# A change to a kernel

A Trainium2 kernel in Tile for eight cores. Each change is traced through the code before it is run; then its result is given, and at the end why.

## The inputs

From the reference program:

~~~python
kernel_name = 'mk_decoder_postln_d1_seqx_r8_2a934d'
~~~

The reference program's inputs, by name, type and shape, before any split over the cores:

~~~text
x: bfloat16 [2, 256, 512]
ctx_4096: bfloat16 [2, 512, 512]
L0_attn_Wq: bfloat16 [512, 512]
L0_attn_bq: bfloat16 [512]
L0_attn_Wk: bfloat16 [512, 512]
L0_attn_bk: bfloat16 [512]
L0_attn_Wv: bfloat16 [512, 512]
L0_attn_bv: bfloat16 [512]
L0_attn_Wo: bfloat16 [512, 512]
L0_attn_bo: bfloat16 [512]
L0_xattn_Wq_w: bfloat16 [512, 512]
L0_xattn_Wq_b: bfloat16 [512]
L0_xattn_Wk_w: bfloat16 [512, 512]
L0_xattn_Wk_b: bfloat16 [512]
L0_xattn_fn_w: bfloat16 [512]
L0_xattn_qn_w: bfloat16 [512]
L0_xattn_kn_w: bfloat16 [512]
L0_ffn_w_gate: bfloat16 [256, 512]
L0_ffn_s_wgate: bfloat16 [256]
L0_ffn_w_up: bfloat16 [256, 512]
L0_ffn_s_wup: bfloat16 [256]
L0_ffn_w_down: bfloat16 [512, 256]
L0_ffn_s_wdown: bfloat16 [512]
L0_ffn_inv_gate: bfloat16 [512]
L0_ffn_inv_up: bfloat16 [512]
L0_ffn_inv_inter: bfloat16 [256]
~~~

## The kernel

This version passes the check below.

~~~python
from concourse import mybir, bass, dve_ops
from concourse.libnrt import PhysicalAddress, logical_to_physical_core_id, get_dma_mask_from_physical
from concourse.kernels.custom_comms.operand import DstId, remote_transfer
ACT = mybir.ActivationFunctionType
OP = mybir.AluOpType
AX = mybir.AxisListType
BF = mybir.dt.bfloat16
F32 = mybir.dt.float32
H = mybir.dt.float16
G4 = ("core_b", "hbm")
THR = 64.0 ** 2
POOL = [mybir.EngineType.Pool]
def input_shard_spec():
    a = ("core_a",)
    return {
        "x": (a, None, None),
        "ctx_4096": (a, None, None),
        "L0_attn_Wq": (G4, None), "L0_attn_bq": (G4,),
        "L0_attn_Wk": (G4, None), "L0_attn_bk": (G4,),
        "L0_attn_Wv": (G4, None), "L0_attn_bv": (G4,),
    }
def kernel(tc, ins, outs):
    nc = tc.nc
    i = {k.replace("L0_", ""): v for k, v in ins.items()}
    with tc.sbuf_pool(name="sb", bufs=1) as sb, tc.psum_pool(name="ps", bufs=7) as ps, tc.manual_schedule():
        body(tc, nc, i, outs[0], sb, ps)
def body(tc, nc, i, out, sb, ps):
    PE, V, A, P, S = nc.tensor, nc.vector, nc.scalar, nc.gpsimd, nc.sync
    def T(shape, dt, name):
        return sb.tile(shape, dt, name=name)
    def bank(shape, dt, name):
        return ps.tile(shape, dt, name=name, tag="bank")
    def mm(o, l, r, a=False, z=False, pos=None):
        kw = {} if pos is None else {"tile_position": pos}
        PE.matmul(o, lhsT=l, rhs=r, start=a, stop=z, skip_group_check=True, **kw)
    def load(eng, name, shape, src, dt=BF):
        t = T(shape, dt, name)
        eng.dma_start(out=t[:], in_=src)
        return t
    def row(k):
        return i[k][:].unsqueeze(0)
    def tiles(k, n=128):
        return i[k].rearrange("(k p) d -> p k d", p=n)
    xt = T([128, 2, 512], BF, "xt")
    xv = i["x"][0].rearrange("(k p) d -> p k d", p=128)
    S.dma_start(out=xt[:, 0, :], in_=xv[:, 0, :])
    A.dma_start(out=xt[:, 1, :], in_=xv[:, 1, :])
    wq = load(S, "wq", [128, 512], i["attn_Wq"][:, :])
    A.preload_act_table_set("natural_log_exp_and_others")
    g = A.partition_id() % 4
    wk = load(S, "wk", [128, 512], i["attn_Wk"][:, :])
    wv = load(S, "wv", [128, 512], i["attn_Wv"][:, :])
    fnB = load(S, "fnB", [128, 512], row("xattn_fn_w").to_broadcast([128, 512]))
    co = load(A, "co", [128, 512], i["ctx_4096"][0][bass.ds(g * 128, 128), :])
    wk2 = load(S, "wk2", [128, 4, 512], tiles("xattn_Wk_w"))
    bkB = load(S, "bkB", [128, 512], row("xattn_Wk_b").to_broadcast([128, 512]))
    gs = S.partition_id() % 4
    xob = T([65, 512], BF, "xob")
    S.dma_start(out=xob[0:64, :], in_=i["x"][0][bass.ds(gs * 64, 64), :])
    S.dma_start(out=xob[64:65, :], in_=row("attn_bo"))
    wo = load(S, "wo", [128, 4, 512], tiles("attn_Wo"))
    wq2 = load(S, "wq2", [128, 4, 512], tiles("xattn_Wq_w"))
    bqB = load(S, "bqB", [128, 512], row("xattn_Wq_b").to_broadcast([128, 512]))
    cx = load(S, "cx", [128, 4, 512], i["ctx_4096"][0].rearrange("(k p) d -> p k d", p=128))
    wg = T([128, 2, 512], BF, "wg")
    wu = T([128, 2, 512], BF, "wu")
    wd = T([128, 4, 256], BF, "wd")
    invB = T([128, 2, 256], BF, "invB")
    iiB = T([128, 128], BF, "iiB")
    def late_loads():
        S.dma_start(out=wg[:], in_=tiles("ffn_w_gate"))
        S.dma_start(out=wu[:], in_=tiles("ffn_w_up"))
        for h in range(2):
            hs = slice(64 * h, 64 * h + 64)
            for n, k in enumerate(["ffn_inv_gate", "ffn_inv_up"]):
                S.dma_start(out=invB[hs, n, :], in_=row(k)[:, 256 * h:256 * h + 256].to_broadcast([64, 256]))
        S.dma_start(out=wd[:], in_=tiles("ffn_w_down"))
        for h in range(2):
            hs = slice(64 * h, 64 * h + 64)
            S.dma_start(out=iiB[hs, :], in_=row("ffn_inv_inter")[:, 128 * h:128 * h + 128].to_broadcast([64, 128]))
    idf = T([128, 128], F32, "idf")
    P.memset(idf[:], 0.0)
    P.affine_select(out=idf[:], in_=idf[:], pattern=[[-1, 128]], compare_op=OP.not_equal, fill=1.0, base=0, channel_multiplier=1)
    cm = T([128, 128], BF, "cm")
    P.memset(cm[:], 0.0)
    P.affine_select(out=cm[:], in_=cm[:], pattern=[[1, 128]], compare_op=OP.is_ge, fill=-1e30, base=0, channel_multiplier=-1)
    bqa = load(P, "bqa", [128, 1], i["attn_bq"][:].unsqueeze(1))
    bvB = load(P, "bvB", [128, 128], row("attn_bv").to_broadcast([128, 128]))
    vr = T([20, 128], BF, "vr")
    for n, k in enumerate(["xattn_fn_w", "xattn_qn_w", "xattn_kn_w", "ffn_s_wdown"]):
        P.dma_start(out=vr[4 * n:4 * n + 4, :], in_=i[k][:].rearrange("(c p) -> c p", p=128))
    warm = T([128, 512], BF, "warm")
    V.memset(warm[:], 0.0)
    onesh = T([128, 64], H, "onesh")
    V.memset(onesh[:], 1.0)
    idb = T([128, 128], BF, "idb")
    V.tensor_copy(out=idb[:], in_=idf[:])
    idh = T([128, 128], H, "idh")
    V.tensor_copy(out=idh[:], in_=idf[:])
    onesc = T([128, 1], H, "onesc")
    V.memset(onesc[:], 1.0)
    meanc = T([128, 1], BF, "meanc")
    V.memset(meanc[:], 1.0 / 512)
    onesp = T([128, 2, 32], H, "onesp")
    V.memset(onesp[:], 0.0)
    V.memset(onesp[:, 0, 0:16], 1.0)
    V.memset(onesp[:, 1, 16:32], 1.0)
    vpad = T([128, 2, 4, 2, 32], H, "vpad")
    V.memset(vpad[:], 0.0)
    eps6 = T([128, 1], F32, "eps6")
    V.memset(eps6[:], 1e-6)
    xi = T([128, 129], F32, "xi")
    V.memset(xi[:, 128:129], 127e-8)
    xs = T([128, 2, 257], F32, "xs")
    V.memset(xs[:, :, 256:257], 127e-8)
    lne6 = T([128, 1], F32, "lne6")
    V.memset(lne6[:], -13.815510557964274)
    eps5 = T([128, 1], F32, "eps5")
    V.memset(eps5[:], 1e-5)
    rb = T([128, 1], F32, "rb")
    V.memset(rb[:], 1536.0)
    one1 = T([128, 1], F32, "one1")
    V.memset(one1[:], 1.0)
    fm = T([128, 4, 2], H, "fm")
    V.memset(fm[:], 1.0)
    hm = T([128, 2], F32, "hm")
    idj = idf[:].rearrange("p (j e) -> p j e", j=4)
    V.tensor_reduce(out=hm[:, 0:1], in_=idj[:, :, 0:16], axis=AX.XY, op=OP.add)
    V.tensor_reduce(out=hm[:, 1:2], in_=idj[:, :, 16:32], axis=AX.XY, op=OP.add)
    bonf = T([128, 8], F32, "bonf")
    V.tensor_reduce(out=bonf[:], in_=idf[:].rearrange("p (h e) -> p h e", h=8), axis=AX.X, op=OP.add)
    V.tensor_scalar(out=hm[:], in0=hm[:], scalar1=0.25, scalar2=None, op0=OP.mult)
    evs = [T([128, 512], BF, f"ev{b}") for b in range(4)]
    for t in evs:
        V.memset(t[:].bitcast(F32), 0.0)
    KT = T([128, 4, 512], H, "KT")
    aT = T([128, 4, 64], H, "aT")
    R4 = T([128, 4, 3], F32, "R4")
    fin = T([128, 256], BF, "fin")
    idx = T([65, 64], BF, "idx")
    P.tensor_copy(out=idx[0:64, :], in_=idf[0:64, 0:64])
    P.memset(idx[64:65, :], 1.0)
    cof = T([128, 512], H, "cof")
    P.tensor_tensor(out=cof[:], in0=co[:], in1=fnB[:], op=OP.mult)
    for n, k in enumerate(["ffn_s_wgate", "ffn_s_wup"]):
        P.dma_start(out=vr[16 + 2 * n:18 + 2 * n, :], in_=i[k][:].rearrange("(c p) -> c p", p=128))
    with tc.collective(replica_groups=[list(range(8))], shared_outs=[KT[:], aT[:], R4[:], *[t[:] for t in evs]], sems=7) as cc:
        bones = T([128, 8], BF, "bones")
        busyb = ps.tile([128, 512], F32, name="busyb", bufs=1)
        def busy(n, cols=512):
            for _ in range(n):
                mm(busyb[:, 0:cols], warm[:, 0:128], warm[:, 0:cols], True, True)
        def trb(srcs, dt=BF):
            p = srcs[0].shape[0]
            t = bank([128, len(srcs), p], dt, "tr")
            for c, b in enumerate(srcs):
                PE.transpose(out=t[:, c, :], in_=b, identity=(idb if dt == BF else idh)[0:p, 0:p])
            return t
        def cols(src):
            return [src[:, c * 128:(c + 1) * 128] for c in range(src.shape[-1] // 128)]
        def ev(e, o, src):
            (e.tensor_copy if e is V else e.copy)(out=o, in_=src)
        def wtr(dst, src, kt, c, e):
            t = trb([src[:, k, c * 128:(c + 1) * 128] for k in range(kt)])
            ev(e, dst[:, c, :], t[:].rearrange("p k q -> p (k q)"))
        def wtr2(dst, src, c, e):
            t = trb([src[:, k, (c + m) * 128:(c + m + 1) * 128] for m in range(2) for k in range(2)], H)
            ev(e, dst[:, c:c + 2, :], t[:].rearrange("p (m k) q -> p m (k q)", m=2))
        def mask(s):
            mm(s[:, :, 0:128], idb[:], cm[:].unsqueeze(1).to_broadcast([128, 2, 128]), True, False)
        def rstd(name, src, eps, scale=1.0):
            t = T([128, src.shape[-1]], F32, name + "_l")
            A.activation(out=t[:], in_=src, func=ACT.Ln, bias=eps[:] if eps is not None else 0.0, scale=scale)
            r = T([128, src.shape[-1]], F32, name)
            A.activation(out=r[:], in_=t[:], func=ACT.Exp, scale=-0.5)
            return r
        def sumsq(src, acc, start):
            V.tensor_tensor_reduce(out=junk[:, 0:src.shape[-1]], in0=src, in1=src, scale=1.0 / 512, scalar=start, op0=OP.mult, op1=OP.add, accum_out=acc)
        def halves(o, src, op, s2=None, op2=OP.bypass, hh=range(2)):
            for h in hh:
                hs, ho = slice(64 * h, 64 * h + 64), slice(64 - 64 * h, 128 - 64 * h)
                V.tensor_scalar(out=o[hs, :], in0=src[hs, :], scalar1=src[ho, :], scalar2=s2[hs, :] if hasattr(s2, "shape") else s2, op0=op, op1=op2)
        junk = T([128, 512], F32, "junk")
        junk2 = T([128, 512], F32, "junk2")
        def gather(sem, dst_of, src_of):
            for arm in tc.SwitchCoreId(POOL, n=4 * 128):
                r = arm.logical % 8
                taken, trs = 0, []
                for d in range(4):
                    peer = arm.logical - r + (r // 4) * 4 + d
                    pa_ = PhysicalAddress.from_phys(logical_to_physical_core_id(peer, arm.node_id_4, trn_type="TRN2"))
                    free = get_dma_mask_from_physical(arm.pa.phys, pa_.phys) & ~taken
                    es = [e for e in range(16) if free >> e & 1][:4]
                    assert len(es) == 4 and pa_.rid == arm.pa.rid
                    m = sum(1 << e for e in es)
                    taken |= m
                    trs.append(remote_transfer(dst_ids=[DstId(rid=pa_.rid, pnc=pa_.pnc)], dma_engine_mask=m, remote_sem=sem.sem, src=src_of(d), dst=dst_of(r % 4)))
                cc.remote_dma_fused(trs)
        def half(t, c):
            return t[:, c % 2, (c // 2) * 64:(c // 2) * 64 + 64]
        sk, sa, sr, *se = cc.sems
        xs_ = T([65, 256], F32, "xs_")
        n = 256
        P.tensor_tensor(out=xs_[:, 0:n], in0=xob[:, 0:n], in1=xob[:, n:2 * n], op=OP.add)
        while n > 1:
            n //= 2
            P.tensor_tensor(out=xs_[:, 0:n], in0=xs_[:, 0:n], in1=xs_[:, n:2 * n], op=OP.add)
        P.tensor_scalar(out=xs_[:, 0:1], in0=xs_[:, 0:1], scalar1=-1.0 / 512, scalar2=None, op0=OP.mult)
        wqT, wkT, wvT = (T([128, 4, 128], BF, n) for n in ("wqT", "wkT", "wvT"))
        xT = T([128, 4, 256], BF, "xT")
        pT0 = T([128, 4, 2, 256], BF, "pT0")
        pT1 = T([128, 4, 2, 128], BF, "pT1")
        busy(4)
        tx0 = trb(cols(xt[:, 0, :]))
        ev(V, xT[:, :, 0:128], tx0[:])
        tx1 = trb(cols(xt[:, 1, :]))
        ev(A, xT[:, :, 128:256], tx1[:])
        tq = trb(cols(wq))
        ev(V, wqT[:], tq[:])
        bqf = T([128, 1], F32, "bqf")
        V.tensor_copy(out=bqf[:], in_=bqa[:])
        tk = trb(cols(wk))
        ev(A, wkT[:], tk[:])
        so = T([128, 1], F32, "so")
        R3 = T([128, 3], F32, "R3")
        A.activation(out=junk2[:], in_=co[:], func=ACT.Square, accum_out=so[:])
        busy(1, 256)
        pq = bank([128, 256], F32, "pq")
        for c in range(4):
            mm(pq[:], wqT[:, c, :], xT[:, c, :], c == 0, c == 3)
        pk = bank([128, 256], F32, "pk")
        for c in range(4):
            mm(pk[:], wkT[:, c, :], xT[:, c, :], c == 0, c == 3)
        tv = trb(cols(wv))
        qm = T([128, 2, 256], H, "qm")
        kT = T([128, 256], H, "kT")
        V.scalar_tensor_tensor(out=qm[:], in0=pq[:].unsqueeze(1).to_broadcast([128, 2, 256]), scalar=bqf[:], in1=hm[:].unsqueeze(2).to_broadcast([128, 2, 256]), op0=OP.add, op1=OP.mult)
        ev(A, kT[:], pk[:])
        lo = T([128, 1], F32, "lo")
        A.activation(out=lo[:], in_=so[:], func=ACT.Ln, bias=eps6[:], scale=1.0 / 512)
        A.activation(out=R3[:, 2:3], in_=lo[:], func=ACT.Exp, scale=0.5)
        A.activation(out=R3[:, 0:1], in_=lo[:], func=ACT.Exp, scale=-0.5)
        ev(V, wvT[:], tv[:])
        V.tensor_copy(out=bones[:], in_=bonf[:])
        sqk = T([128, 3, 256], BF, "sqk")
        V.tensor_tensor(out=sqk[:, 0, :], in0=kT[:], in1=kT[:], op=OP.mult)
        V.tensor_tensor(out=sqk[:, 1:3, :], in0=qm[:], in1=qm[:], op=OP.mult)
        sb0 = [bank([128, 2, 256], F32, f"s0{j}") for j in range(4)]
        for j in range(4):
            mask(sb0[j])
        for e in range(2):
            for j in range(4):
                mm(sb0[j][:, e, :], kT[32 * j:32 * j + 32, 0:128], qm[32 * j:32 * j + 32, e, :], False, True, (32 * j, 0))
        for j in range(4):
            A.activation(out=pT0[:, j], in_=sb0[j][:], func=ACT.Exp)
        wk2T = T([128, 4, 512], BF, "wk2T")
        woT = T([128, 4, 512], H, "woT")
        wq2T = T([128, 4, 512], H, "wq2T")
        coT = T([128, 4, 128], H, "coT")
        tco = trb(cols(cof), H)
        pvv = bank([128, 2, 128], F32, "pvv")
        for kt in range(2):
            for c in range(4):
                mm(pvv[:, kt, :], xT[:, c, kt * 128:(kt + 1) * 128], wvT[:, c, :], kt == 0 and c == 0, c == 3)
        pv5 = pvv[:].rearrange("p k (j e d) -> p k j e d", j=4, e=2)
        bv5 = bvB[:].rearrange("p (j e d) -> p j e d", j=4, e=2)
        ev(V, coT[:], tco[:])
        pn = bank([128, 4, 8], F32, "pn")
        for kt in range(2):
            mm(pn[:, kt, :], sqk[:, 0, 128 * kt:128 * kt + 128], bones[:], kt == 0, True)
        for kt in range(2):
            for e in range(2):
                mm(pn[:, 2 + kt, :], sqk[:, 1 + e, 128 * kt:128 * kt + 128], bones[:], False, e == 1)
        nb = T([128, 2], BF, "nb")
        V.tensor_reduce(out=nb[:], in_=pn[:].rearrange("p (u k) h -> p u (k h)", u=2), axis=AX.X, op=OP.max)
        for e in range(2):
            for kt in range(2):
                V.tensor_tensor(out=vpad[:, kt, :, e, e * 16:(e + 1) * 16], in0=pv5[:, kt, :, e, :], in1=bv5[:, :, e, :], op=OP.add)
        sb1 = [bank([128, 2, 128], F32, f"s1{j}") for j in range(4)]
        ptn = bank([1, 2, 128], BF, "ptn")
        for u in range(2):
            PE.transpose(out=ptn[:, u, :], in_=nb[:, u:u + 1], identity=idb[:])
        n2 = T([1, 2], F32, "n2")
        V.tensor_reduce(out=n2[:], in_=ptn[:], axis=AX.X, op=OP.max)
        flag = T([1, 1], mybir.dt.int32, "flag")
        V.tensor_scalar(out=flag[:], in0=n2[:, 0:1], scalar1=n2[:, 1:2], scalar2=THR, op0=OP.mult, op1=OP.is_gt)
        for js in ((0, 1), (2, 3)):
            for j in js:
                mask(sb1[j])
            for e in range(2):
                for j in js:
                    mm(sb1[j][:, e, :], kT[32 * j:32 * j + 32, 128:256], qm[32 * j:32 * j + 32, e, 128:256], False, True, (32 * j, 0))
        for j in range(4):
            A.activation(out=pT1[:, j], in_=sb1[j][:], func=ACT.Exp)
        pa = bank([128, 256], F32, "pa")
        pl = bank([128, 256], F32, "pl")
        def av(kt):
            for dst, lf in ((pl, lambda j, e: onesp[:, e, :]), (pa, lambda j, e: vpad[:, kt, j, e, :])):
                for e in range(2):
                    for j in range(4):
                        mm(dst[32 * j:32 * j + 32, kt * 128:256], lf(j, e), (pT1 if kt else pT0)[:, j, e, :], kt == 0 and e == 0, e == 1, (0, 32 * j))
        av(0)
        big = nc.values_load(flag[0:1, 0:1], engines=(mybir.EngineType.PE, mybir.EngineType.DVE, mybir.EngineType.Activation), min_val=0, max_val=1, skip_runtime_bounds_check_because="a comparison's result")
        selc = T([128, 4], F32, "selc")
        par = T([128, 2], F32, "par")
        with tc.If(big > 0):
            sel = T([128, 4, 128], BF, "sel")
            V.tensor_reduce(out=selc[:], in_=idf[:, 0:8].rearrange("p (j e) -> p j e", e=2), axis=AX.X, op=OP.add)
            V.tensor_copy(out=sel[:], in_=selc[:].unsqueeze(2).to_broadcast([128, 4, 128]))
            V.tensor_reduce(out=par[:], in_=idf[:, 0:8].rearrange("p (j e) -> p e j", e=2), axis=AX.X, op=OP.add)
            nm = T([128, 2, 256], BF, "nm")
            V.memset(nm[:], 0.0)
            mxb = T([128, 2, 8], BF, "mxb")
            for qt in range(2):
                n = 128 * (qt + 1)
                for j in range(4):
                    pm = bank([128, 2, 256], F32, "pm")
                    mm(pm[:, :, n - 128:n], cm[:], idb[:].unsqueeze(1).to_broadcast([128, 2, 128]), True, False)
                    for e in range(2):
                        mm(pm[:, e, 0:n], qm[32 * j:32 * j + 32, e, qt * 128:(qt + 1) * 128], kT[32 * j:32 * j + 32, 0:n], False, True, (32 * j, 0))
                    V.tensor_reduce(out=mxb[:, qt, 2 * j:2 * j + 2], in_=pm[:, :, 0:n], axis=AX.X, op=OP.max, negate=True)
                pmt = bank([8, 128], BF, "pmt")
                PE.transpose(out=pmt[:], in_=mxb[:, qt, :], identity=idb[:])
                for e in range(2):
                    V.tensor_scalar(out=nm[0:8, e, qt * 128:(qt + 1) * 128], in0=pmt[:], scalar1=par[0:8, e:e + 1], scalar2=None, op0=OP.mult)
            for kt in range(2):
                n = 256 - 128 * kt
                for j in range(4):
                    s = bank([128, 2, n], F32, "s")
                    mask(s)
                    mm(s[:], sel[:, j, :], nm[:, :, kt * 128:256], False, False)
                    mm(s[:], kT[32 * j:32 * j + 32, kt * 128:(kt + 1) * 128], qm[32 * j:32 * j + 32, :, kt * 128:256], False, True, (32 * j, 0))
                    A.activation(out=(pT1 if kt else pT0)[:, j], in_=s[:], func=ACT.Exp)
            av(0)
        av(1)
        lnl = T([128, 256], F32, "lnl")
        rl = T([128, 256], F32, "rl")
        mine = T([128, 4, 64], H, "mine")
        A.activation(out=lnl[:], in_=pl[:], func=ACT.Ln)
        A.activation(out=rl[:], in_=lnl[:], func=ACT.Exp, scale=-1.0)
        wtr(wk2T, wk2, 4, 0, V)
        V.tensor_tensor(out=mine[:].rearrange("p g t -> p (g t)"), in0=pa[:], in1=rl[:], op=OP.mult)
        gather(sa, lambda q: aT[:, q, :], lambda d: mine[:, d, :])
        cc.wait_inc(sa, 16, acquire=[aT[:]])
        wtr(wk2T, wk2, 4, 1, A)
        wtr(wk2T, wk2, 4, 2, V)
        wtr(wk2T, wk2, 4, 3, A)
        dgo = T([128, 128], H, "dgo")
        V.tensor_scalar(out=dgo[:], in0=idh[:], scalar1=R3[:, 2:3], scalar2=None, op0=OP.mult)
        epsk = T([128, 1], F32, "epsk")
        V.tensor_scalar(out=epsk[:], in0=so[:], scalar1=1e-6 / 512, scalar2=1e-12, op0=OP.mult, op1=OP.add)
        fn = T([128, 4, 512], H, "fn")
        f4 = T([128, 4], F32, "f4")
        def fn_v(k):
            V.tensor_tensor_reduce(out=fn[:, k, :], in0=cx[:, k, :], in1=fnB[:], scale=1.0, scalar=0.0, op0=OP.mult, op1=OP.add, accum_out=f4[:, k:k + 1])
        fn_v(0)
        wb = bank([128, 4], F32, "wb")
        for c in range(4):
            for k in range(4):
                mm(wb[:, c:c + 1], wo[:, k, c * 128:(c + 1) * 128], meanc[:], c == 0 and k == 0, k == 3)
        wbar = T([128, 4], F32, "wbar")
        V.tensor_scalar(out=wbar[:], in0=wb[:], scalar1=-1.0, scalar2=None, op0=OP.mult)
        def wctr(dst, src, c, w, e):
            t = trb([src[:, k, c * 128:(c + 1) * 128] for k in range(4)], src.dtype)
            f = t[:].rearrange("p k q -> p (k q)")
            if e is V:
                V.tensor_scalar(out=dst[:, c, :], in0=f, scalar1=w, scalar2=None, op0=OP.add)
            else:
                A.activation(out=dst[:, c, :], in_=f, func=ACT.Identity, bias=w)
        wctr(woT, wo, 0, wbar[:, 0:1], A)
        fn_v(1)
        xoc = T([65, 512], H, "xoc")
        V.tensor_scalar(out=xoc[:], in0=xob[:], scalar1=xs_[:, 0:1], scalar2=None, op0=OP.add)
        myk = T([128, 4, 128], H, "myk")
        for m in range(2):
            pk2 = bank([128, 2, 128], F32, f"pk2{m}")
            for u in range(2):
                f = slice(256 * m + 128 * u, 256 * m + 128 * u + 128)
                for c in range(4):
                    mm(pk2[:, u, :], wk2T[:, c, f], coT[:, c, :], u == 0 and c == 0, False)
                mm(pk2[:, u, :], bkB[:, f], dgo[:], False, True)
            ev((V, A)[m], myk[:, 2 * m:2 * m + 2, :], pk2[:])
        for arm in tc.SwitchCoreId(POOL, n=4 * 128):
            r = arm.logical % 8
            for o in (2, 3, 1):
                peer = arm.logical - r + (r // 4) * 4 + (r ^ o) % 4
                pa_ = PhysicalAddress.from_phys(logical_to_physical_core_id(peer, arm.node_id_4, trn_type="TRN2"))
                es = [e for e in range(16) if get_dma_mask_from_physical(arm.pa.phys, pa_.phys) >> e & 1]
                es = es[8 * (r % 2):8 * (r % 2) + 8]
                assert len(es) == 8 and pa_.rid == arm.pa.rid
                cc.remote_dma_fused([remote_transfer(dst_ids=[DstId(rid=pa_.rid, pnc=pa_.pnc)], dma_engine_mask=sum(1 << e for e in es), remote_sem=sk.sem, src=myk[:].rearrange("p c s -> p (c s)"), dst=KT[:, r % 4, :])])
            P.tensor_copy(out=KT[:, r % 4, :], in_=myk[:].rearrange("p c s -> p (c s)"))
        cc.wait_inc(sk, 24, acquire=[KT[:]])
        wctr(woT, wo, 1, wbar[:, 1:2], V)
        wctr(woT, wo, 2, wbar[:, 2:3], A)
        wctr(woT, wo, 3, wbar[:, 3:4], V)
        sqk2 = T([128, 4, 128], BF, "sqk2")
        V.tensor_tensor(out=sqk2[:], in0=myk[:], in1=myk[:], op=OP.mult)
        pv = trb([vr[:]])
        wtr(wq2T, wq2, 4, 0, A)
        po = bank([128, 256], F32, "po")
        wds = T([128, 4, 256], H, "wds")
        wgs = T([128, 2, 512], H, "wgs")
        wus = T([128, 2, 512], H, "wus")
        vc = T([128, 20], F32, "vc")
        qk = T([128, 4], F32, "qk")
        def wds_p(k):
            P.tensor_scalar(out=wds[:, k, :], in0=wd[:, k, :], scalar1=vc[:, 12 + k:13 + k], scalar2=None, op0=OP.mult)
        for c in range(4):
            for h in range(2):
                mm(po[64 * h:64 * h + 64, :], aT[:, c, :], woT[:, c, 256 * h:256 * h + 256], c == 0, False, (0, 64 * h))
        V.tensor_copy(out=vc[:], in_=pv[:, 0, :])
        V.scalar_tensor_tensor(out=qk[:], in0=vc[:, 4:8], scalar=512.0 ** -0.5, in1=vc[:, 8:12], op0=OP.mult, op1=OP.mult)
        for h in range(2):
            mm(po[64 * h:64 * h + 64, :], idx[:], xoc[:, 256 * h:256 * h + 256], False, True, (0, 64 * h))
        wtr(wq2T, wq2, 4, 1, A)
        prk = bank([128, 1], F32, "prk")
        for f in range(4):
            mm(prk[:], sqk2[:, f, :], onesc[:], f == 0, f == 3)
        lk = T([128, 1], F32, "lk")
        A.activation(out=lk[:], in_=prk[:], func=ACT.Ln, bias=epsk[:], scale=1.0 / 512)
        A.activation(out=R3[:, 1:2], in_=lk[:], func=ACT.Exp, scale=-0.5)
        gather(sr, lambda q: R4[:, q, :], lambda d: R3[:])
        cc.wait_inc(sr, 16, acquire=[R4[:]])
        P.memset(wg[0:1, 0, 0:1], 0.0)
        late_loads()
        xo = T([128, 256], H, "xo")
        V.tensor_copy(out=xo[:], in_=po[:])
        ss1 = T([128, 1], F32, "ss1")
        sumsq(xo[:], ss1[:], 0.5e-5)
        t1 = trb(cols(xo), H)
        x1T = T([128, 2, 128], H, "x1T")
        V.tensor_copy(out=x1T[:], in_=t1[:])
        v1 = T([128, 1], F32, "v1")
        halves(v1, ss1, OP.add)
        wtr(wq2T, wq2, 4, 2, V)
        wtr(wq2T, wq2, 4, 3, V)
        l1 = T([128, 1], F32, "l1")
        r1 = T([128, 1], F32, "r1")
        sd1 = T([128, 1], F32, "sd1")
        epsq = T([128, 1], F32, "epsq")
        A.activation(out=l1[:], in_=v1[:], func=ACT.Ln)
        A.activation(out=sd1[:], in_=l1[:], func=ACT.Exp, scale=0.5)
        A.activation(out=epsq[:], in_=l1[:], func=ACT.Exp, bias=lne6[:])
        A.activation(out=r1[:], in_=l1[:], func=ACT.Exp, scale=-0.5)
        dgq = T([128, 64], H, "dgq")
        V.tensor_scalar(out=dgq[:], in0=idh[:, 0:64], scalar1=sd1[:], scalar2=None, op0=OP.mult)
        x1 = T([128, 256], H, "x1")
        A.activation(out=x1[:], in_=xo[:], func=ACT.Copy, scale=r1[:])
        pq2 = bank([128, 4, 64], F32, "pq2")
        dgc = T([128, 4, 128], H, "dgc")
        P.tensor_tensor(out=dgc[:, 0:2, :], in0=idh[:].unsqueeze(1).to_broadcast([128, 2, 128]), in1=R4[:, 0:2, 1:2].to_broadcast([128, 2, 128]), op=OP.mult)
        for q in (2, 3):
            V.tensor_scalar(out=dgc[:, q, :], in0=idh[:], scalar1=R4[:, q, 1:2], scalar2=None, op0=OP.mult)
        wgT = T([128, 4, 256], H, "wgT")
        wuT = T([128, 4, 256], H, "wuT")
        for c in range(4):
            for f in range(4):
                mm(pq2[:, f, :], wq2T[:, c, f * 128:(f + 1) * 128], half(x1T, c), c == 0 and f == 0, False)
        for f in range(4):
            mm(pq2[:, f, :], bqB[:, f * 128:(f + 1) * 128], dgq[:], False, True)
        busy(2)
        prb = bank([128, 256], F32, "prb")
        for h in range(2):
            mm(prb[64 * h:64 * h + 64, :], onesh[:], dgc[:, 2 * h:2 * h + 2, :].rearrange("p q s -> p (q s)"), True, True, (0, 64 * h))
        rkB = T([128, 256], F32, "rkB")
        q2 = T([128, 4, 64], H, "q2")
        q2s = T([128, 4, 64], H, "q2s")
        V.tensor_tensor(out=q2[:], in0=pq2[:], in1=qk[:].unsqueeze(2).to_broadcast([128, 4, 64]), op=OP.mult)
        A.activation(out=q2s[:], in_=pq2[:], func=ACT.Square)
        A.copy(out=rkB[:], in_=prb[:])
        pS = bank([128, 2, 128], F32, "pS")
        KT4 = KT[:].rearrange("p g (c s) -> p g c s", c=4)
        for c in range(4):
            for h in range(2):
                mm(pS[64 * h:64 * h + 64], q2[:, c, :], KT4[:, 2 * h:2 * h + 2, c, :], c == 0, c == 3, (0, 64 * h))
        prq = bank([128, 1], F32, "prq")
        for c in range(4):
            for h in range(2):
                mm(prq[64 * h:64 * h + 64, :], q2s[:, c, :], onesc[:], c == 0, c == 3, (0, 64 * h))
        fn_v(2)
        Ss = T([128, 256], F32, "Ss")
        mx = T([128, 1], F32, "mx")
        V.tensor_tensor_reduce(out=Ss[:], in0=pS[:].rearrange("p a b -> p (a b)"), in1=rkB[:], scale=1.0, scalar=-3e38, op0=OP.mult, op1=OP.max, accum_out=mx[:])
        busy(2)
        rq = rstd("rq", prq[:], epsq, 1.0 / 512)
        for k in range(2):
            P.tensor_scalar(out=wgs[:, k, :], in0=wg[:, k, :], scalar1=vc[:, 16 + k:17 + k], scalar2=None, op0=OP.mult)
        wds_p(0)
        mn = T([128, 1], F32, "mn")
        V.tensor_scalar(out=mn[:], in0=mx[:], scalar1=-1.0, scalar2=None, op0=OP.mult)
        nbias = T([128, 1], F32, "nbias")
        halves(nbias, mn, OP.min, rq, OP.mult)
        p2 = T([128, 256], H, "p2")
        A.activation(out=p2[:], in_=Ss[:], func=ACT.Exp, bias=nbias[:], scale=rq[:])
        busy(4)
        fn_v(3)
        V.tensor_scalar(out=fm[:, :, 0], in0=f4[:], scalar1=1.0 / 512, scalar2=None, op0=OP.mult)
        V.tensor_copy(out=fm[:, :, 1], in_=R4[:, :, 2])
        t2 = trb(cols(p2), H)
        p2T = T([128, 2, 128], H, "p2T")
        V.tensor_tensor(out=p2T[:].rearrange("p j (h t) -> p j h t", h=2), in0=t2[:].rearrange("p j (h t) -> p j h t", h=2), in1=R4[:, :, 0:1].rearrange("p (h j) o -> p j h o", h=2).to_broadcast([128, 2, 2, 64]), op=OP.mult)
        for k in range(2):
            A.activation(out=wus[:, k, :], in_=wu[:, k, :], func=ACT.Copy, scale=vc[:, 18 + k:19 + k])
        pA = bank([128, 256], F32, "pA")
        pL = bank([128, 2], F32, "pL")
        for c in range(4):
            for h in range(2):
                mm(pL[64 * h:64 * h + 64, :], half(p2T, c), fm[:, c, :], c == 0, c == 3, (0, 64 * h))
        for c in range(4):
            for h in range(2):
                mm(pA[64 * h:64 * h + 64, :], half(p2T, c), fn[:, c, 256 * h:256 * h + 256], c == 0, c == 3, (0, 64 * h))
        rl2 = T([128, 1], F32, "rl2")
        V.reciprocal(out=rl2[:], in_=pL[:, 1:2])
        nm2 = T([128, 1], F32, "nm2")
        V.scalar_tensor_tensor(out=nm2[:], in0=pL[:, 0:1], scalar=-1.0, in1=rl2[:], op0=OP.mult, op1=OP.mult)
        b2 = T([128, 1], F32, "b2")
        A.activation(out=b2[:], in_=nm2[:], func=ACT.Square)
        A.activation(out=b2[:], in_=b2[:], func=ACT.Identity, scale=-1.0, bias=eps5[:])
        y2 = T([128, 256], H, "y2")
        V.scalar_tensor_tensor(out=y2[:], in0=pA[:], scalar=rl2[:], in1=x1[:], op0=OP.mult, op1=OP.add)
        ss2 = T([128, 1], F32, "ss2")
        sumsq(y2[:], ss2[:], 0.0)
        v2 = T([128, 1], F32, "v2")
        halves(v2, ss2, OP.add)
        wtr2(wuT, wus, 0, A)
        busy(3)
        busy(1)
        r2 = rstd("r2", v2[:], b2)
        x2 = T([128, 256], BF, "x2")
        V.tensor_scalar(out=x2[:], in0=y2[:], scalar1=nm2[:], scalar2=r2[:], op0=OP.add, op1=OP.mult)
        am = T([128, 2], F32, "am")
        V.tensor_tensor(out=xs[:, 0, 0:256], in0=x2[:], in1=invB[:, 0, :], op=OP.mult)
        P.tensor_tensor(out=xs[:, 1, 0:256], in0=x2[:], in1=invB[:, 1, :], op=OP.mult)
        for u in range(2):
            V.tensor_reduce(out=am[:, u:u + 1], in_=xs[:, u, :], axis=AX.X, op=OP.max, apply_absolute_value=True)
        for k in range(1, 4):
            wds_p(k)
        wdT = T([128, 2, 512], H, "wdT")
        wtr2(wuT, wus, 2, A)
        wtr2(wgT, wgs, 0, A)
        wtr2(wgT, wgs, 2, A)
        busy(3)
        busy(2)
        sc = T([128, 2], F32, "sc")
        rc = T([128, 2], F32, "rc")
        qh = T([128, 2, 256], H, "qh")
        qT = T([128, 2, 2, 128], BF, "qT")
        nsc = T([128, 1], F32, "nsc")
        scc = T([128, 1], F32, "scc")
        def scale_(u, hh=range(2)):
            halves(sc[:, u:u + 1], am[:, u:u + 1], OP.max, 1.0 / 127, OP.mult, hh)
        def rnd(u):
            V.tensor_scalar(out=qh[:, u, :], in0=xs[:, u, 0:256], scalar1=rc[:, u:u + 1], scalar2=1536.0, op0=OP.mult, op1=OP.add)
        def clip(u):
            V.tensor_scalar(out=qh[:, u, :], in0=qh[:, u, :], scalar1=1536.0, scalar2=127.0, op0=OP.subtract, op1=OP.min)
        pg = bank([128, 128], F32, "pg")
        pu = bank([128, 128], F32, "pu")
        def gemm(u, w, pp):
            for c in range(4):
                for h in range(2):
                    mm(pp[64 * h:64 * h + 64, :], half(qT[:, u], c), w[:, c, 128 * h:128 * h + 128], c == 0, c == 3, (0, 64 * h))
        def flip(u):
            return trb([qh[:, u, j * 128:(j + 1) * 128] for j in range(2)], H)
        def floor_(u, t):
            V.tensor_scalar(out=qT[:, u], in0=t[:], scalar1=-127.0, scalar2=None, op0=OP.max)
        gt = T([128, 128], F32, "gt")
        ex = T([128, 128], F32, "ex")
        scale_(0)
        scale_(1, [0])
        V.reciprocal(out=rc[:, 0:1], in_=sc[:, 0:1])
        scale_(1, [1])
        rnd(0)
        V.reciprocal(out=rc[:, 1:2], in_=sc[:, 1:2])
        clip(0)
        t30 = flip(0)
        busy(1)
        rnd(1)
        clip(1)
        t31 = flip(1)
        floor_(0, t30)
        V.tensor_scalar(out=nsc[:], in0=sc[:, 0:1], scalar1=-1.0, scalar2=None, op0=OP.mult)
        V.tensor_tensor(out=scc[:], in0=sc[:, 0:1], in1=sc[:, 1:2], op=OP.mult)
        gemm(0, wgT, pg)
        A.activation(out=ex[:], in_=pg[:], func=ACT.Exp, scale=nsc[:])
        floor_(1, t31)
        V.tensor_scalar(out=gt[:], in0=pg[:], scalar1=scc[:], scalar2=None, op0=OP.mult)
        gemm(1, wuT, pu)
        A.activation(out=ex[:], in_=ex[:], func=ACT.Ln, bias=one1[:])
        A.activation(out=ex[:], in_=ex[:], func=ACT.Exp, scale=-1.0)
        wdb = bank([128, 2], F32, "wdb")
        for c in range(2):
            for k in range(4):
                mm(wdb[:, c:c + 1], wds[:, k, c * 128:(c + 1) * 128], meanc[:], c == 0 and k == 0, k == 3)
        wdm = T([128, 2], F32, "wdm")
        A.activation(out=wdm[:], in_=wdb[:], func=ACT.Copy, scale=-1.0)
        ut = T([128, 128], F32, "ut")
        V.tensor_tensor(out=ut[:], in0=pu[:], in1=gt[:], op=OP.mult)
        wctr(wdT, wds, 0, wdm[:, 0:1], A)
        wctr(wdT, wds, 1, wdm[:, 1:2], A)
        busy(3)
        it = T([128, 128], BF, "it")
        V.custom_op(dve_ops.TENSOR_MUL_SAT, out=it[:], in0=ut[:], in1=ex[:], s0=10.0, s1=-10.0)
        V.tensor_tensor(out=xi[:, 0:128], in0=it[:], in1=iiB[:], op=OP.mult)
        ai = T([128, 1], F32, "ai")
        V.tensor_reduce(out=ai[:], in_=xi[:], axis=AX.X, op=OP.max, apply_absolute_value=True)
        busy(2)
        si = T([128, 1], F32, "si")
        halves(si, ai, OP.max, 1.0 / 127, OP.mult)
        ri = T([128, 1], F32, "ri")
        V.reciprocal(out=ri[:], in_=si[:])
        qi = T([128, 128], H, "qi")
        V.tensor_scalar(out=qi[:], in0=xi[:, 0:128], scalar1=ri[:], scalar2=1536.0, op0=OP.mult, op1=OP.add)
        V.tensor_scalar(out=qi[:], in0=qi[:], scalar1=1536.0, scalar2=127.0, op0=OP.subtract, op1=OP.min)
        t4 = trb([qi[:]], H)
        qiT = T([128, 2, 64], BF, "qiT")
        V.tensor_scalar(out=qiT[:], in0=t4[:, 0, :].rearrange("p (h t) -> p h t", h=2), scalar1=-127.0, scalar2=None, op0=OP.max)
        pd = bank([128, 256], F32, "pd")
        for c in range(2):
            for h in range(2):
                mm(pd[64 * h:64 * h + 64, :], qiT[:, c, :], wdT[:, c, 256 * h:256 * h + 256], c == 0, c == 1, (0, 64 * h))
        y3 = T([128, 256], H, "y3")
        V.scalar_tensor_tensor(out=y3[:], in0=pd[:], scalar=si[:], in1=x2[:], op0=OP.mult, op1=OP.add)
        ss3 = T([128, 1], F32, "ss3")
        sumsq(y3[:], ss3[:], 0.5e-5)
        v3 = T([128, 1], F32, "v3")
        halves(v3, ss3, OP.add)
        r3 = rstd("r3", v3[:], None)
        V.tensor_scalar(out=fin[:], in0=y3[:], scalar1=r3[:], scalar2=None, op0=OP.mult)
        for arm in tc.SwitchCoreId(POOL, n=4 * 128):
            r = arm.logical % 8
            dst = PhysicalAddress.from_phys(logical_to_physical_core_id(arm.logical - r, arm.node_id_4, trn_type="TRN2"))
            es = [e for e in range(16) if get_dma_mask_from_physical(arm.pa.phys, dst.phys) >> e & 1]
            assert dst.rid == arm.pa.rid
            n = len(es) // 2
            p0 = 64 * (r % 2)
            cc.remote_dma_fused([
                remote_transfer(dst_ids=[DstId(rid=dst.rid, pnc=dst.pnc)], dma_engine_mask=sum(1 << e for e in es[h * n:h * n + n]), remote_sem=se[r // 2].sem,
                                src=fin[64 * h:64 * h + 64, :], dst=evs[r // 2][p0:p0 + 64, 256 * h:256 * h + 256])
                for h in range(2)])
            if r == 0:
                for b in range(4):
                    cc.wait_inc(se[b], 2 * (16, 8)[b // 2], acquire=[evs[b][:]])
        for b, t in enumerate(evs):
            (S, A)[b % 2].dma_start(out=out[b // 2, 128 * (b % 2):128 * (b % 2) + 128, :], in_=t[:])
~~~

## The check

Each version is built for the chip and then run in the instruction-level simulator with its race detector on. The run must end, and the outputs must be finite and agree with the reference within bounds. A version can fail by a data race, a semaphore race, a deadlock, NaN or inf, wrong values, a read of memory that it has not written, or a refusal by the build. The simulator fills memory that was never written with NaN and refuses most reads of bytes that still belong to an earlier tile. Tile gives a tile its slot at its first write; tiles of one tag take their slots in the order in which the code first writes them, while other ready work may be reordered; a deadlock over slots is found when the kernel is built.

## Change 1, to the kernel above

~~~diff
--- before.py
+++ after.py
@@ -248,9 +248,8 @@
         sb0 = [bank([128, 2, 256], F32, f"s0{j}") for j in range(4)]
         for j in range(4):
             mask(sb0[j])
-        for e in range(2):
-            for j in range(4):
-                mm(sb0[j][:, e, :], kT[32 * j:32 * j + 32, 0:128], qm[32 * j:32 * j + 32, e, :], False, True, (32 * j, 0))
+        for j in range(4):
+            mm(sb0[j][:], kT[32 * j:32 * j + 32, 0:128], qm[32 * j:32 * j + 32, :, :], False, True, (32 * j, 0))
         for j in range(4):
             A.activation(out=pT0[:, j], in_=sb0[j][:], func=ACT.Exp)
         wk2T = T([128, 4, 512], BF, "wk2T")
@@ -287,9 +286,8 @@
         for js in ((0, 1), (2, 3)):
             for j in js:
                 mask(sb1[j])
-            for e in range(2):
-                for j in js:
-                    mm(sb1[j][:, e, :], kT[32 * j:32 * j + 32, 128:256], qm[32 * j:32 * j + 32, e, 128:256], False, True, (32 * j, 0))
+            for j in js:
+                mm(sb1[j][:], kT[32 * j:32 * j + 32, 128:256], qm[32 * j:32 * j + 32, :, 128:256], False, True, (32 * j, 0))
         for j in range(4):
             A.activation(out=pT1[:, j], in_=sb1[j][:], func=ACT.Exp)
         pa = bank([128, 256], F32, "pa")
@@ -300,6 +298,10 @@
                     for j in range(4):
                         mm(dst[32 * j:32 * j + 32, kt * 128:256], lf(j, e), (pT1 if kt else pT0)[:, j, e, :], kt == 0 and e == 0, e == 1, (0, 32 * j))
         av(0)
+        wb = busyb[:, 0:4]
+        for c in range(4):
+            for k in range(4):
+                mm(wb[:, c:c + 1], wo[:, k, c * 128:(c + 1) * 128], meanc[:], c == 0 and k == 0, k == 3)
         big = nc.values_load(flag[0:1, 0:1], engines=(mybir.EngineType.PE, mybir.EngineType.DVE, mybir.EngineType.Activation), min_val=0, max_val=1, skip_runtime_bounds_check_because="a comparison's result")
         selc = T([128, 4], F32, "selc")
         par = T([128, 2], F32, "par")
@@ -353,13 +355,8 @@
         f4 = T([128, 4], F32, "f4")
         def fn_v(k):
             V.tensor_tensor_reduce(out=fn[:, k, :], in0=cx[:, k, :], in1=fnB[:], scale=1.0, scalar=0.0, op0=OP.mult, op1=OP.add, accum_out=f4[:, k:k + 1])
-        fn_v(0)
-        wb = bank([128, 4], F32, "wb")
-        for c in range(4):
-            for k in range(4):
-                mm(wb[:, c:c + 1], wo[:, k, c * 128:(c + 1) * 128], meanc[:], c == 0 and k == 0, k == 3)
         wbar = T([128, 4], F32, "wbar")
-        V.tensor_scalar(out=wbar[:], in0=wb[:], scalar1=-1.0, scalar2=None, op0=OP.mult)
+        V.tensor_scalar(out=wbar[:], in0=wb, scalar1=-1.0, scalar2=None, op0=OP.mult)
         def wctr(dst, src, c, w, e):
             t = trb([src[:, k, c * 128:(c + 1) * 128] for k in range(4)], src.dtype)
             f = t[:].rearrange("p k q -> p (k q)")
@@ -368,9 +365,9 @@
             else:
                 A.activation(out=dst[:, c, :], in_=f, func=ACT.Identity, bias=w)
         wctr(woT, wo, 0, wbar[:, 0:1], A)
-        fn_v(1)
         xoc = T([65, 512], H, "xoc")
         V.tensor_scalar(out=xoc[:], in0=xob[:], scalar1=xs_[:, 0:1], scalar2=None, op0=OP.add)
+        fn_v(0)
         myk = T([128, 4, 128], H, "myk")
         for m in range(2):
             pk2 = bank([128, 2, 128], F32, f"pk2{m}")
@@ -391,6 +388,7 @@
                 cc.remote_dma_fused([remote_transfer(dst_ids=[DstId(rid=pa_.rid, pnc=pa_.pnc)], dma_engine_mask=sum(1 << e for e in es), remote_sem=sk.sem, src=myk[:].rearrange("p c s -> p (c s)"), dst=KT[:, r % 4, :])])
             P.tensor_copy(out=KT[:, r % 4, :], in_=myk[:].rearrange("p c s -> p (c s)"))
         cc.wait_inc(sk, 24, acquire=[KT[:]])
+        fn_v(1)
         wctr(woT, wo, 1, wbar[:, 1:2], V)
         wctr(woT, wo, 2, wbar[:, 2:3], A)
         wctr(woT, wo, 3, wbar[:, 3:4], V)
~~~

### Trace

1. The hunks in order.
 - Hunk 1: the sb0 scores become one matmul per j over both e, writing banks s00 to s03 and reading kT and qm.
 - Hunk 2: the same for sb1, in pairs of j.
 - Hunk 3: `wb = busyb[:, 0:4]` and its 16 matmuls move to just after `av(0)`, before the `values_load`, reading wo and meanc.
 - Hunk 4: the tag "bank" tile wb and `fn_v(0)` go, and wbar reads `wb`.
 - Hunk 5: `fn_v(1)` leaves its place and `fn_v(0)` comes after xoc.
 - Hunk 6: `fn_v(1)` comes after `cc.wait_inc(sk, 24, ...)`.

2. Shapes of hunk 1. The output `sb0[j][:]` is [128, 2, 256] F32, 512 columns and 2048 bytes, exactly one bank. The moving operand `qm[32 * j:32 * j + 32, :, :]` is [32, 2, 256] fp16, 512 elements, and the stationary operand is [32, 128]. Both start at partition 32j, as `(32 * j, 0)` says. The Trainium skill (PSUM) limits one matmul to one bank and 512 output columns, so 512 is legal.

3. Does the wider matmul add and overwrite in the right columns? `mask` has start=True and writes `s[:, :, 0:128]`, columns 0..127 and 256..383. It clears the bank's bits, then sets those 256. For j=0 the merged matmul without start adds there and overwrites 128..255 and 384..511, whose bits are clear. The old e=0 matmul already spanned 128 added and 128 overwritten columns, and e=1 the other such pair. The results are element by element the same for j=1 and j=3, each in its own bank.

4. Can two row tiles now meet in one bank? The order was e0j0, e0j1, e0j2, e0j3, e1j0...; now it is j0, j1, j2, j3. Row tile 32j writes only sb0[j]. The neighbouring matmuls at j=0 and j=1 use different row tiles and different banks. The preceding mask uses all 128 rows, so it shares row group j with the matmul that follows into that bank, and TensorE matmuls complete in program order. No row-tile collision arises.

5. Hunk 2. `sb1[j][:]` is [128, 2, 128], 256 columns. The mask covers all of them, so every column adds. `qm[..., :, 128:256]` is [32, 2, 128] with a step of 256 between the e halves, a free-dimension step inside the partition. Pair (0,1) runs mask 0, mask 1, mm 0, mm 1; pair (2,3) likewise. The exps that read sb0 and sb1 follow the last write of each tile through the tracked dependency.

6. Hunk 3: who else owns busyb? `busyb = ps.tile([128, 512], F32, name="busyb", bufs=1)` is one bank beside seven of tag "bank", eight in all. The last earlier writer is `busy(1, 256)`, long before and on PE. The next is `busy(2)` after the pq2 bias matmuls. Between them stand the wb matmuls and wbar's read. Could that busy overwrite wb before wbar reads it? It is a tracked write after read on the same tile. Besides, the po matmuls, earlier on PE, need woT slices that ScalarE and VectorE make from wbar. The read is therefore finished first.

7. Accumulation in wb. c=0, k=0 has start and clears the bits of the whole busyb bank, stale busy columns included. k=1..3 add to column 0. For c=1, k=0 without start the bit of column 1 is clear, so it overwrites; k=1..3 add. At c=3, k=3 the last sum closes with stop. No busy matmul stands between the sixteen, so no other start clears a bit midway. M is 128, covering all four quadrants, and wbar reads exactly columns 0..3.

8. Are the sources ready, and can PE block for ever? meanc is a VectorE memset far earlier. wo comes from `load(S, "wo", ...)`: the loads before it depend on no PE result, and `late_loads` is issued much later. PE may stall on that DMA before `values_load`, which costs time only. The flag chain (nb, ptn, n2) precedes it on PE.

9. The conditional block. wb is written outside and read after it. Inside, PSUM writes go to pm, pmt, s and, through `av(0)`, pl and pa; no `busy` is called. busyb lives through either branch, as pl does between `av(0)` and its Ln read. Its bank is not in the rotation of tag "bank", so no s or pm can take it.

10. Does removing one "bank" tile create a slot cycle? The sequence after pl and pa is now four wk2T transposes, woT 0, pk20, pk21, woT 1, 2, 3, pv, wq2T 0, po, wq2T 1, prk, t1. With seven slots, a tile finds one free if the one seven earlier and all before it are released. For pk21 that is pa, read by `mine` earlier. For po it is pk20, emptied into myk earlier. po itself is read by xo before t1, three tiles on. Later pq2, prb, pS, prq, t2, pL, pA are each read well within seven tiles. No tile waits on a reader issued behind it.

11. The fn_v moves. fn[:, 0] and f4[:, 0:1] are written after xoc, and fn[:, 1] and f4[:, 1:2] after the sk wait. The first reader of f4 is the `fm[:, :, 0]` write after `fn_v(3)`; the first of fn is pA, later. cx and fnB are input loads, not overwritten. wbar, xoc and ev into myk do not read fn. `wait_inc` acquires KT only, and no increment count changes: sk still 24, sa and sr still 16.

12. Names. `wb` is now an access pattern, so `wb[:, c:c + 1]` slices it and `in0=wb` passes it directly. It is bound before its loop. VectorE reads one PSUM input and writes SBUF F32, which is legal. wdb for the down projection is a separate tile.

13. No fault remains. The riskiest new access is the wb accumulation in the bank shared with `busy`; it is closed by the absence of any busy call between `mm(wb[:, c:c + 1], ...)` and wbar's read, together with the woT dependency. The merged score matmuls fit one bank and keep the bit pattern. The forecast is that the version passes.

Verdict before the run: it passes the check (chance of passing: 93 in 100).

### Result

The version passed the check.

## Why change 1 passed

A near version deadlocked:

~~~text
concourse.bass_interp.DeadlockException: Deadlock detected!
Tile pm_425 (needed by I-417, BassTileConditionalBlock from kernel.py::308) is waiting for a slot of tag 'bank' of pool 'ps' (bufs=7); only 3 of that tag's slots are held (by pa_375, pl_376, wb_393), but this control-flow block can't start until as many are free as its body uses.
If the tiles on a line above must be live at the same time, raise bufs= for their tag or give some of them another tag.
Core 0, ins I-529, InstMatmult from kernel.py::35 deadlocked waiting for instruction I-497, InstActivation from kernel.py::335 to complete in instruction I-529
[cut]
~~~

From that version to this one:

~~~diff
--- before.py
+++ after.py
@@ -299,5 +299,5 @@
                         mm(dst[32 * j:32 * j + 32, kt * 128:256], lf(j, e), (pT1 if kt else pT0)[:, j, e, :], kt == 0 and e == 0, e == 1, (0, 32 * j))
         av(0)
-        wb = bank([128, 4], F32, "wb")
+        wb = busyb[:, 0:4]
         for c in range(4):
             for k in range(4):
@@ -357,5 +357,5 @@
             V.tensor_tensor_reduce(out=fn[:, k, :], in0=cx[:, k, :], in1=fnB[:], scale=1.0, scalar=0.0, op0=OP.mult, op1=OP.add, accum_out=f4[:, k:k + 1])
         wbar = T([128, 4], F32, "wbar")
-        V.tensor_scalar(out=wbar[:], in0=wb[:], scalar1=-1.0, scalar2=None, op0=OP.mult)
+        V.tensor_scalar(out=wbar[:], in0=wb, scalar1=-1.0, scalar2=None, op0=OP.mult)
         def wctr(dst, src, c, w, e):
             t = trb([src[:, k, c * 128:(c + 1) * 128] for k in range(4)], src.dtype)
~~~

The easy place to break is the conditional block. The wb matmuls now come before `with tc.If(big > 0):`, and their reader `V.tensor_scalar(out=wbar[:], in0=wb, ...)` comes after it, so the sums must stay live across the block. The body takes "bank" tiles for pm, pmt and s.

The rule comes from the message: a control-flow block "can't start until as many are free as its body uses". In the near version `wb = bank([128, 4], F32, "wb")` makes pa, pl and wb the three holders of seven slots. Four are free, and the block waits for pm_425. wb is released only by a read behind the block, so nothing can advance.

`wb = busyb[:, 0:4]` puts the sums in the bank declared with `name="busyb", bufs=1`, outside tag "bank". Only pa and pl are held, five slots are free, and the pass shows that five suffice.

Sharing the bank is safe: no `busy` call stands between the sixteen wb matmuls and wbar's read, and `busy(2)` follows the po matmuls, which need woT slices made from wbar. c == 0, k == 0 starts and clears the bank's bits; columns 1 to 3 then overwrite first and add after, as the Trainium skill (PSUM) describes. The merged sb0 matmul fills exactly 512 columns, one bank.

On a chip. No chip run of this version is shown, and a pass in the simulator leaves that open.

The trace in hindsight. The forecast was right. Steps 6, 7 and 9 decided it: busyb is untouched in between, and "Its bank is not in the rotation of tag "bank"". Step 9 did not count the slots the block needs at entry, and step 10 counted only the rotation after it, so the near version's deadlock was not foreseen. With pa and pl held, five of seven are free; with wb also held, four.

Step 8 is false in "The flag chain (nb, ptn, n2) precedes it on PE": nb and n2 are VectorE reductions, and only the two ptn transposes run on PE.

The result settles the doubts about slots, the shared bank in the simulator and the wider score matmuls. The busyb argument of step 6 recounts correctly.

To carry over. When a PSUM result is moved so that it is written before a conditional block and read after it, count the slots of its tag still held at the block's entry against what the body needs. If it borrows another tile's bank, check every writer of that bank up to the read.
